# A change to a kernel

A Trainium2 kernel in raw Bass. Each change is traced through the code before it is run; then its result is given, and at the end why.

## The kernel

This version passes the check below. Parts that the changes do not touch are left out, as marked.

~~~python
import concourse.bass as bass
from concourse import mybir
from contextlib import ExitStack
F32 = mybir.dt.float32
F16 = mybir.dt.float16
I32 = mybir.dt.int32
ALU = mybir.AluOpType
ACT = mybir.ActivationFunctionType
AX = mybir.AxisListType
def gnn_stack_kernel(nc, a, out):
    B, N, F = a["x"].shape
    H = a["L0_gnn_W2"].shape[0]
# ... lines 13 to 28 left out
    XC = 512
    NXC = B * F // XC
    GX = XC // F
    ctx = ExitStack()
    with ctx:
        def sb(name, shape, dt=F32):
            return ctx.enter_context(nc.sbuf_tensor(name, shape, dt))
# ... lines 36 to 73 left out
        beta = sb("beta", [N, F])
# ... lines 75 to 85 left out
        var = sb("var", [N, B])
        dif = sb("dif", [N, B])
        msum = sb("msum", [N, B])
        std = sb("std", [N, B])
# ... lines 90 to 139 left out
        SLOT = (1, 2, 4, 5)
# ... lines 141 to 145 left out
        stat = acc[:, 2, GS * F:GS * F + 6 * F].rearrange("p (k f) -> p k f", f=F)
# ... lines 147 to 183 left out
        loads = [
# ... lines 185 to 190 left out
            (gamma[:, :], spread(a["L2_gnn_gamma"], F)), (beta[:, :], spread(a["L2_gnn_beta"], F)),
# ... lines 192 to 204 left out
        every = slice(0, B)
        halves = (slice(0, B // 2), slice(B // 2, B))
        most, last_ones = slice(0, 3 * B // 4), slice(3 * B // 4, B)
        def layernorm_std(act, n, cols=every):
            act.wait_ge(s_var64, n)
            nc.scalar.activation(std[:, cols], var[:, cols], ACT.Sqrt, bias=eps_col[:, 0:1], scale=1.0 / F)\
              .then_inc(s_std, 1)
        def layernorm_var(dve, n, cols=every):
            v = nc.vector
            m0, q0, m1, q1 = (bn6[:, cols, k] for k in (1, 2, 4, 5))
            v.tensor_tensor(msum[:, cols], m0, m1, ALU.add)
            v.tensor_tensor(dif[:, cols], m0, m1, ALU.subtract)
            v.tensor_tensor(var[:, cols], q0, q1, ALU.add).then_inc(s_lnstep, 1)
            dve.wait_ge(s_lnstep, 2 * n - 1)
            v.scalar_tensor_tensor(out=dif[:, cols], in0=dif[:, cols], scalar=F / 4.0, in1=dif[:, cols],
                                   op0=ALU.mult, op1=ALU.mult).then_inc(s_lnstep, 1)
            dve.wait_ge(s_lnstep, 2 * n)
            v.tensor_tensor(var[:, cols], var[:, cols], dif[:, cols], ALU.add).then_inc(s_var64, 1)
        def layernorm_rstd(dve, n, cols=every):
            v = nc.vector
            dve.wait_ge(s_std, n)
            v.reciprocal(rstd[:, cols], std[:, cols]).then_inc(s_rstd, 1)
            dve.wait_ge(s_rstd, n)
            v.scalar_tensor_tensor(out=nmr[:, cols], in0=msum[:, cols], scalar=-0.5, in1=rstd[:, cols],
                                   op0=ALU.mult, op1=ALU.mult).then_inc(s_ln, 1)
# ... lines 230 to 280 left out
        def unit(pair, first, count):
            return slots[:, pair * SU * SW:(pair + 1) * SU * SW].rearrange("p (t c) -> p t c", c=SW)[:, first:first + count, 0:H]
# ... lines 283 to 318 left out
        def pe_host_ranks(pe, g, p):
# ... lines 320 to 324 left out
            for q in range(GS):
                cols = slice(q * N, (q + 1) * N)
                nc.tensor.matmul(pA3[:, cols], rankT[:, cols], host[:, p, cols], start=False, stop=(q == GS - 1))
            for q in range(GS):
                cols = slice(q * N, (q + 1) * N)
                last = nc.tensor.matmul(pH[:, cols], host[:, p, cols], ident16[:, :], start=True, stop=True)
# ... lines 331 to 449 left out
        def act_rank(act, g, p, first, count):
            act.wait_ge(s_rank, g + 1)
            for t in range(first, first + count):
                last = nc.scalar.activation(rs[:, p, :, t, :], pA3[:, :].rearrange("p (q j) -> p q j", q=GS),
                                            ACT.Copy, bias=-float(t))
            if first + count == SC:
                last.then_inc(s_rs, 1)
        def act_rank_nodes(act, g):
            act.wait_ge(s_rkT, g + 1)
            act.wait_ge(s_first, g + 1)
            for q in range(GS):
                cols = slice(q * N, (q + 1) * N)
                last = nc.scalar.activation(rankT[:, cols], pA3[:, cols], ACT.Identity, bias=shift[:, q:q + 1])
# ... lines 463 to 510 left out
        def dve_rows(dve, g):
            v = nc.vector
            dve.wait_ge(s_dc, g + 1)
            v.scalar_tensor_tensor(out=over[:, :, :], in0=pSmall[:, 0:GS].unsqueeze(2).broadcast_to([N, GS, NC]),
                                   scalar=1.0 / SS, in1=cand[:, :].unsqueeze(1).broadcast_to([N, GS, NC]),
                                   op0=ALU.mult, op1=ALU.subtract).then_inc(s_nop, 1)
            v.tensor_scalar(degp[:, :], pSmall[:, 0:GS], float(SS - 1), None, ALU.add).then_inc(s_degp, 1)
            dve.wait_ge(s_nop, 9 * g + 1)
            v.tensor_scalar(rounded[:, :, :], over[:, :, :], 1.0 / SS, WHOLE, ALU.max, ALU.add).then_inc(s_nop, 1)
# ... lines 520 to 526 left out
        def dve_count_full(dve, g):
            v = nc.vector
            dve.wait_ge(s_nop, 9 * g + 3)
            v.tensor_reduce(nfull[:, :], over[:, :, :], AX.X, ALU.add).then_inc(s_nop, 1)
        def dve_own(dve, g):
            v = nc.vector
            dve.wait_ge(s_nop, 9 * g + 4)
            v.tensor_scalar(chunks[:, ds(g * GS, GS)], nfull[0:1, :], 1.0, None, ALU.add)
            v.tensor_scalar(own[:, :], nfull[:, :], float(SC), float(SC * MINC), ALU.mult, ALU.add).then_inc(s_nop, 1)
# ... lines 536 to 540 left out
        def dve_pieces(dve, g):
            v = nc.vector
            dve.wait_ge(s_nop, 9 * g + 6)
            v.tensor_scalar(least[:, :], left[:, :], float(SS - 1), -1.0, ALU.max, ALU.add).then_inc(s_nop, 1)
            dve.wait_ge(s_nop, 9 * g + 7)
            v.tensor_scalar(whole[:, :], least[:, :], 1.0 / SS, WHOLE, ALU.mult, ALU.add).then_inc(s_nop, 1)
            dve.wait_ge(s_nop, 9 * g + 8)
            v.tensor_scalar(pieces[:, :], whole[:, :], WHOLE, None, ALU.subtract).then_inc(s_pieces, 1)
        def dve_pads(dve, g, p):
            v = nc.vector
            dve.wait_ge(s_pieces, g + 1)
            v.scalar_tensor_tensor(out=pad[:, :], in0=pieces[:, :], scalar=-float(SS), in1=left[:, :],
                                   op0=ALU.mult, op1=ALU.add).then_inc(s_nop, 1)
        def dve_neg_pads(dve, g, p):
            v = nc.vector
            dve.wait_ge(s_nop, 9 * g + 9)
            v.tensor_scalar(neg_pad[:, p, :], pad[:, :], -float(SS - 1), 1.0 / SU, ALU.add, ALU.mult).then_inc(s_n, 1)
        def dve_first_rows(dve, g, p):
# ... lines 559 to 561 left out
            nc.vector.tensor_tensor(end[:, :], pSmall[:, 0:GS], pieces[:, :], ALU.add)
            nc.vector.scalar_tensor_tensor(out=shift[:, :], in0=pSmall[:, 0:GS], scalar=float(SS), in1=own[:, :],
                                           op0=ALU.mult, op1=ALU.subtract).then_inc(s_first, 1)
# ... lines 565 to 571 left out
        def dve_host_rows(dve, g, p):
            dve.wait_ge(s_from, g + 1)
            nc.vector.tensor_tensor(host[:, p, :], host[:, p, :], inside, ALU.mult).then_inc(s_host, 1)
# ... lines 575 to 587 left out
        def dve_half(k, q):
            sums = acc[:, q, :].rearrange("p (t h) -> p t h", t=SU)
            nc.vector.scalar_tensor_tensor(out=sums, in0=unit((q + k) % 2, 0, SU), scalar=0.0, in1=sums,
                                           op0=ALU.min, op1=ALU.add).then_inc(s_free[k], 1)
# ... lines 592 to 629 left out
        def dve_update(dve, b):
# ... lines 631 to 633 left out
            nc.vector.tensor_tensor(xb, pU, xb, ALU.add).then_inc(s_x0, 1)
# ... lines 635 to 641 left out
        def pool_sum(pool, b, g, q, total, first):
# ... lines 643 to 646 left out
            if not (known(b) and b == B - 1):
                pool.reg_add(first, total, 1)
                pool.wait_ge(s_D, first)
            else:
                pool.reg_add(first, total, B)
                pool.wait_ge(s_free[1], first)
            nc.gpsimd.tensor_tensor(acc[:, q, 0:2 * H], acc[:, q, 0:2 * H], acc[:, q, 2 * H:4 * H], ALU.add)
            shared = acc2[:, q % 2, :]
            nc.gpsimd.tensor_tensor(shared[:, 0:H], shared[:, 0:H], shared[:, H:2 * H], ALU.add).then_inc(s_half, 1)
            pool.wait_ge(s_half, b + 1)
            nc.gpsimd.tensor_tensor(hm2[:, q % 2, 0:H], shared[:, 0:H], shared[:, 2 * H:3 * H], ALU.add).then_inc(s_hm, 1)
        with nc.Block() as block:
# ... lines 659 to 730 left out
            def _(act):
# ... lines 732 to 734 left out
                nc.scalar.activation(std[:, 0:1], eps_col[:, 0:1], ACT.Sqrt)
# ... lines 736 to 786 left out
            def _(dve):
# ... lines 788 to 815 left out
                v.tensor_scalar(row_slots[0:1, :], row_i[0:1, :], -float(SS), None, ALU.mult)
                settled(v.tensor_scalar(cand[:, :], cand_i[:, :], float(SC) / SS, -1.0 / SS, ALU.mult, ALU.add))
# ... lines 818 to 827 left out
                settled(v.tensor_tensor(wac[0:F, 0:H], w1a[:, :], w1b[:, :], ALU.add))
                v.tensor_copy(wac[0:F, H:2 * H], w1b[:, :])
                settled(v.tensor_scalar(wac[:, 0:H], wac[:, 0:H], -1.0, None, ALU.mult))
# ... lines 831 to 839 left out
                settled(v.tensor_reduce(cnt_col[:, :], bank[1][:, 0:B], AX.X, ALU.add))
# ... lines 841 to 845 left out
                v.tensor_scalar(unscale[:, :], wexp[:, :], -(2.0 ** -8), None, ALU.mult)
                settled(v.reciprocal(wscale[:, :], wexp[:, :]))
                settled(v.tensor_scalar(wscale[:, :], wscale[:, :], 2.0 ** 8, None, ALU.mult))
                settled(v.tensor_scalar(wac[:, :], wac[:, :], wscale[0:F + 1, :], None, ALU.mult))
# ... lines 850 to 908 left out
            def _(pool):
# ... lines 910 to 937 left out
                first = pool.alloc_register("pool_next_difference")
# ... lines 939 to 941 left out
                def step(b, g, u, q, nxt, p, use):
                    if not (known(b) and b + 2 >= B):
                        pool_low(pool, b + 2, (q + 2) % GS)
                    pool_sum(pool, b, g, q, total, first)
# ... lines 946 to 970 left out
        with nc.Block() as block:
            @block.tensor
            def _(pe):
# ... lines 974 to 978 left out
                with pe.Fori(0, NI) as i:
                    for st in range(ST):
                        for u in range(2):
# ... lines 982 to 989 left out
                            for q in range(GS if st != 1 else 0):
                                cols = slice(q * N, (q + 1) * N)
                                if st == 0:
                                    last = nc.tensor.matmul(ps[0:F + 1, cols], h1[:, u, q, :],
                                                            adjT[:, ds((b0 + q) * N, N)], start=True, stop=True)
                                elif st in (3, 5):
                                    last = nc.tensor.matmul(ps[:, cols], msg[:, u, cols],
                                                            adjT[:, ds((b0 + q) * N, N)], start=True, stop=True)
                                elif st in (2, 4):
                                    w = l1w1 if st == 2 else l1w2
                                    last = nc.tensor.matmul(ps[:, cols], hid[:, u, cols], w[:, :], start=True, stop=True)
                                else:
                                    last = nc.tensor.matmul(ps[:, q * F:(q + 1) * F], hid[:, u, cols], l1wo[:, :],
# ... lines 1003 to 1030 left out
            def _(pool):
# ... lines 1032 to 1034 left out
                with pool.Fori(0, NI) as i:
                    for u in range(2):
                        pool.wait_ge(s_p1[u], ST * i + ST - 1)
                        adj_g = adjT[:, ds(grp(u, i) * GS * N, GS * N)].rearrange("p (q j) -> p q j", q=GS)
                        g.tensor_tensor(adj_g, adj_g, ident[:, :].unsqueeze(1).broadcast_to([N, GS, N]), ALU.add)
            @block.vector
            def _(dve):
# ... lines 1042 to 1047 left out
                def pair_stats(i, first, count):
                    for e in range(first, first + count):
                        last = stats(2 * GS * i + e)
                    return last
                def group_pair(i, before):
                    for st in (2, 4):
                        for u in range(2):
                            dve.wait_ge(s_p1[u], ST * i + st + 1)
                            bias = l1b1 if st == 2 else l1b2
                            nc.vector.tensor_tensor(
                                msg[:, u, :].rearrange("p (q d) -> p q d", q=GS),
                                l1_bank(u, st)[:, :].rearrange("p (q d) -> p q d", q=GS),
                                bias[:, :].unsqueeze(1).broadcast_to([N, GS, D1]), ALU.add).then_inc(s_c1[u], 1)
# ... lines 1061 to 1068 left out
                    for u in range(2):
                        dve.wait_ge(s_p1[u], ST * i + ST)
                        nc.vector.tensor_tensor(up3[u], l1_bank(u, ST - 1)[:, 0:GS * F].rearrange("p (q f) -> p q f", q=GS),
                                                l1bo[:, :].unsqueeze(1).broadcast_to([N, GS, F]), ALU.add)\
                          .then_inc(s_c1[u], 1)
                    for u in range(2):
                        dve.wait_ge(s_c1[u], ST * i + ST)
                        nc.vector.tensor_tensor(up3[u], up3[u],
                                                nm[:, ds(GS * grp(u, i), GS)].unsqueeze(2).broadcast_to([N, GS, F]),
                                                ALU.mult).then_inc(s_t1[u], 1)
                    for u in range(2):
                        xg = x[:, ds(GS * grp(u, i) * F, GS * F)]
                        dve.wait_ge(s_t1[u], 2 * i + 1)
                        nc.vector.tensor_tensor(xg, xg, upd[:, u, :], ALU.add).then_inc(s_t1[u], 1)
# ... lines 1083 to 1111 left out
        with nc.Block() as block:
            @block.tensor
            def _(pe):
                def neighbours(i, u):
                    pe.wait_ge(s_hn2[u], i + 1)
                    for q in range(GS):
                        odd = q % 2
                        first = (SLOT[q] - 1 + odd) * F
                        last = nc.tensor.matmul(bank[4 * u][:, (q // 2) * N:(q // 2 + 1) * N],
                                                hn[:, u, first:first + 2 * F],
# ... lines 1122 to 1144 left out
                    for q in range(GS):
                        norm_graph(s_hn2[u], u, GS * u, q, q == GS - 1)
                layernorm_std(act, 6, last_ones)
                act.wait_ge(s_ln, 6)
                with act.Fori(0, NI - 1) as i:
                    for u in range(2):
                        act.wait_ge(s_agg2[u], i + 1)
                        for q in range(GS):
                            norm_graph(s_hn2[u], u, GS * grp(u, i + 1), q, q == GS - 1)
            @block.vector
            def _(dve):
                v = nc.vector
                dve.wait_ge(s_bn1, NI)
                layernorm_var(dve, 6, last_ones)
                layernorm_rstd(dve, 6, last_ones)
                def copy_sums(i, u):
                    dve.wait_ge(s_agg2[u], i + 1)
                    v.tensor_copy(msg[:, u, 0:2 * N], bank[4 * u][:, 0:2 * N]).then_inc(s_aggs2[u], 1)
                def write_y(i, u):
                    b0 = GS * grp(u, i)
                    dve.wait_ge(s_lin2[u], i + 1)
                    v.tensor_tensor(y[:, ds(b0 * F, GS * F)].rearrange("p (q f) -> p q f", q=GS),
                                    bank[4 * u + 1][:, 0:GS * F].rearrange("p (q f) -> p q f", q=GS),
                                    l2b[:, :].unsqueeze(1).broadcast_to([N, GS, F]), ALU.add).then_inc(s_y2[u], 1)
                def stats_y(i, u):
                    b0 = GS * grp(u, i)
                    dve.wait_ge(s_y2[u], i + 1)
                    for q in range(GS):
                        last = v.bn_stats(bn6[:, ds(b0 + q, 1), :].rearrange("p a t -> p (a t)"),
                                          y[:, ds((b0 + q) * F, F)])
                    return last
                def pair(i):
                    for u in range(2):
                        ahead = following(i, u)
                        if ahead is not None:
                            copy_sums(*ahead)
                        before = preceding(i, u)
                        if before is not None:
                            stats_y(*before)
                        write_y(i, u)
                copy_sums(0, 0)
                pairs(dve, pair)
                stats_y(NI - 1, 1).then_inc(s_sq, 1)
                m0, q0, m1, q1 = (bn6[:, :, k] for k in (1, 2, 4, 5))
                dve.wait_ge(s_sq, 1)
                v.tensor_tensor(dif[:, :], m0, m0, ALU.mult)
                v.tensor_tensor(msum[:, :], m1, m1, ALU.mult)
                v.tensor_tensor(var[:, :], q0, q1, ALU.add).then_inc(s_sq, 1)
                dve.wait_ge(s_sq, 2)
                v.tensor_tensor(dif[:, :], dif[:, :], msum[:, :], ALU.add).then_inc(s_sq, 1)
                dve.wait_ge(s_sq, 3)
                v.scalar_tensor_tensor(out=ss[:, :], in0=dif[:, :], scalar=F / 2.0, in1=var[:, :],
                                       op0=ALU.mult, op1=ALU.add).then_inc(s_sq, 1)
        s_nrm = sem("row_norms_ready")
        s_y = [sem(f"y_chunk_normalised{k}") for k in range(2)]
        s_cutmask = sem("block_mask_step")
        s_ms = sem("y_masked_sums_made")
        s_blk = sem("own_blocks_cut")
        s_tot = sem("blocks_added_up")
        s_vb = sem("batchnorm_step")
        s_mean = sem("batchnorm_mean_ready")
        s_d = [sem(f"y_chunk_centred{k}") for k in range(2)]
        s_dq = sem("y_chunk_squared")
        s_dms = sem("y_square_chunk_summed")
        s_var = sem("batchnorm_std_ready")
        s_ya = sem("y_chunk_scaled")
        s_yb = sem("y_chunk_shifted")
        s_yc = sem("y_chunk_masked_relu")
        s_xn = sem("x_updated_layer2")
        s_bn2 = sem("layer3_stats_made")
        s_hn3 = [sem(f"l3_h_normalised{u}") for u in range(2)]
        s_agg3 = [sem(f"l3_neighbours_summed{u}") for u in range(2)]
        s_aggs3 = [sem(f"l3_neighbour_sums_copied{u}") for u in range(2)]
        s_lin3 = [sem(f"l3_hidden_made{u}") for u in range(2)]
        s_tanh = [sem(f"l3_tanh_made{u}") for u in range(2)]
        s_dh = [sem(f"l3_product_made{u}") for u in range(2)]
        s_xb = [sem(f"l3_x_with_bias_made{u}") for u in range(2)]
        s_new = [sem(f"l3_x_updated{u}") for u in range(2)]
        s_out = [sem(f"stored{u}") for u in range(2)]
        s_lnq = sem("l3_scales_step")
# ... lines 1225 to 1234 stand in the diff
        def xc(c):
            return x[:, ds(c * XC, XC)]
        def g3(ap):
            return ap.rearrange("p (g f) -> p g f", f=F)
        def per_graph(t, c):
# ... lines 1240 to 1250 stand in the diff
            v.tensor_tensor(xc(c), xc(c), yc(c), ALU.add).then_inc(s_xn, 1)
            dve.wait_ge(s_xn, c + 1)
# ... lines 1253 to 1265 stand in the diff
            dve.wait_ge(s_lnq, 6 * k + 1)
            v.tensor_scalar(var[:, cols], var[:, cols], 1.0 / F, EPS, ALU.mult, ALU.add)
            v.scalar_tensor_tensor(out=dif[:, cols], in0=dif[:, cols], scalar=0.25, in1=dif[:, cols],
                                   op0=ALU.mult, op1=ALU.mult).then_inc(s_lnq, 1)
            dve.wait_ge(s_lnq, 6 * k + 2)
# ... lines 1271 to 1277 stand in the diff
            dve.wait_ge(s_lnq, 6 * k + 4)
            v.tensor_tensor(error, error, var[:, cols], ALU.mult).then_inc(s_lnq, 1)
            dve.wait_ge(s_lnq, 6 * k + 5)
            v.scalar_tensor_tensor(out=rstd[:, cols], in0=error, scalar=1.5, in1=root, op0=ALU.add, op1=ALU.mult)             .then_inc(s_lnq, 1)
# ... lines 1282 to 1295 stand in the diff
                dve.wait_ge(s_agg3[u], i + 1)
                v.tensor_copy(msg[:, u, :], bank[4 * u][:, :]).then_inc(s_aggs3[u], 1)
            def update(i, u):
                if i > 0:
                    dve.wait_ge(s_out[u], 16 * i)
                v.tensor_tensor(upd[:, u, :].rearrange("p (q f) -> p q f", q=GS),
                                x[:, ds(GS * grp(u, i) * F, GS * F)].rearrange("p (q f) -> p q f", q=GS),
                                l3b2[:, :].unsqueeze(1).broadcast_to([N, GS, F]), ALU.add).then_inc(s_xb[u], 1)
                dve.wait_ge(s_dh[u], i + 1)
                dve.wait_ge(s_xb[u], i + 1)
# ... lines 1306 to 1318 stand in the diff
                if i > 0:
# ... lines 1320 to 1332 stand in the diff
                act.wait_ge(s_yb, c + 1)
                for b in range(c * GX + half * GX // 2, c * GX + (half + 1) * GX // 2):
                    yb = y[:, b * F:(b + 1) * F]
                    last = act.activation(yb, yb, ACT.Relu, scale=nm[:, b:b + 1])
                last.then_inc(s_yc, 1)
            def norm_group(i, u):
                if u == 0 and i % QC == 0:
                    act.wait_ge(s_ln3, i // QC + 1)
                for q in range(GS):
                    norm_graph(s_hn3[u], u, GS * grp(u, i), q, q == GS - 1)
            nc.scalar.activation(cnt_col[:, 0:1], eps_col[:, 0:1], ACT.Tanh)
            for c in range(LEAD - 1):
                masked_relu(c, 0)
                masked_relu(c, 1)
            norm_group(0, 0)
            norm_group(0, 1)
            masked_relu(LEAD - 1, 0)
            masked_relu(LEAD - 1, 1)
            for i in range(NI):
                for u in range(2):
                    if i + 1 < NI:
                        act.wait_ge(s_agg3[u], i + 1)
                        norm_group(i + 1, u)
                    act.wait_ge(s_lin3[u], i + 1)
                    nc.scalar.activation(hid[:, u, 0:2 * N], bank[4 * u + 1][:, 0:2 * N], ACT.Tanh,
                                         bias=l3b1[:, 0:1]).then_inc(s_tanh[u], 1)
                    if i + LEAD < NXC:
                        masked_relu(i + LEAD, u)
        def normalise(eng, ops, k):
            with eng.Fori(0, NXC // 2) as n:
                c = 2 * n + k
                ops.tensor_tensor(g3(yc(c)), g3(yc(c)), per_graph(ss, c), ALU.mult).then_inc(s_y[k], 1)
        def centre(eng, ops, k):
            with eng.Fori(0, NXC // 2) as n:
                c = 2 * n + k
                ops.tensor_tensor(g3(yc(c)), g3(yc(c)), per_feature(stat[:, 1, :]), ALU.subtract).then_inc(s_d[k], 1)
        with nc.Block() as block:
            @block.tensor
            def _(pe):
                for c in range(NXC):
                    pe.wait_ge(s_y[c % 2], c // 2 + 1)
                    last = nc.tensor.matmul(bank[0][0:GX, :], nm[:, c * GX:(c + 1) * GX], y[:, c * XC:(c + 1) * XC],
                                            start=(c == 0), stop=(c == NXC - 1))
                last.then_inc(s_ms, 1)
                pe.wait_ge(s_blk, 1)
                nc.tensor.matmul(bank[1][:, :], ones[0:GX, :], blk, start=True, stop=True).then_inc(s_tot, 1)
                for c in range(NXC):
                    pe.wait_ge(s_dq, c + 1)
                    nc.tensor.matmul(bank[2][0:GX, :], nm[:, c * GX:(c + 1) * GX], tmp[:, 2 + c % 2, :],
                                     start=(c == 0), stop=(c == NXC - 1)).then_inc(s_dms, 1)
                pe.wait_ge(s_blk, 2)
                nc.tensor.matmul(bank[3][:, :], ones[0:GX, :], blk, start=True, stop=True).then_inc(s_tot, 1)
                def neighbours(i, u):
                    pe.wait_ge(s_hn3[u], i + 1)
                    ps = bank[4 * u]
                    for q in range(GS):
                        odd = q % 2
                        first = (SLOT[q] - 1 + odd) * F
                        nc.tensor.matmul(ps[:, (q // 2) * N:(q // 2 + 1) * N], hn[:, u, first:first + 2 * F],
                                         adjT[:, ds((GS * grp(u, i) + q) * N, N)], start=(odd == 0), stop=(odd == 1))
                    for t in range(GS // 2):
                        first = SLOT[2 * t] * F
                        last = nc.tensor.transpose(ps[:, (2 + t) * N:(3 + t) * N], hn[:, u, first:first + 2 * F],
                                                   ident[:, :])
                    last.then_inc(s_agg3[u], 1)
                def hidden(i, u):
                    pe.wait_ge(s_aggs3[u], i + 1)
                    nc.tensor.matmul(bank[4 * u + 1][:, 0:2 * N], l3wb[:, :], msg[:, u, 0:2 * N], start=True, stop=False)
                    nc.tensor.matmul(bank[4 * u + 1][:, 0:2 * N], l3wa[:, :], msg[:, u, 2 * N:4 * N],
                                     start=False, stop=True).then_inc(s_lin3[u], 1)
                def product(i, u):
                    pe.wait_ge(s_tanh[u], i + 1)
                    if not (known(i) and i == 0):
                        pe.wait_ge(s_new[u], i)
                    for t in range(GS // 2):
                        last = nc.tensor.matmul(bank[4 * u + 2][:, t * 2 * F:(t + 1) * 2 * F],
                                                hid[:, u, t * N:(t + 1) * N], l3w2[:, :], start=True, stop=True)
                    last.then_inc(s_dh[u], 1)
                def pair(i):
                    for u in range(2):
                        ahead, behind = following(i, u), preceding(i, u)
                        if ahead is not None:
                            neighbours(*ahead)
                        hidden(i, u)
                        if behind is not None:
                            product(*behind)
                neighbours(0, 0)
                pairs(pe, pair)
                product(NI - 1, 1)
            @block.vector
            def _(dve):
                v = nc.vector
                steps = [0]
                def settled(ins):
                    steps[0] += 1
                    ins.then_inc(s_vb, 1)
                    dve.wait_ge(s_vb, steps[0])
                dve.wait_ge(s_nrm, 1)
                settled(v.tensor_scalar(ss[:, :], ss[:, :], 1e-12, None, ALU.max))
                settled(v.reciprocal(ss[:, :], ss[:, :]))
                normalise(dve, v, 0)
                dve.wait_ge(s_ms, 1)
                dve.wait_ge(s_cutmask, 3)
                v.tensor_tensor(blk, bank[0][0:GX, :], block_mask, ALU.mult).then_inc(s_blk, 1)
                dve.wait_ge(s_tot, 1)
                settled(v.tensor_reduce(stat[:, 0, :], bank[1][:, :].rearrange("p (g f) -> p f g", f=F), AX.X, ALU.add))
                v.tensor_scalar(stat[:, 1, :], stat[:, 0, :], rcnt[:, :], None, ALU.mult).then_inc(s_mean, 1)
                dve.wait_ge(s_mean, 1)
                centre(dve, v, 0)
                dve.wait_ge(s_dms, NXC)
                v.tensor_tensor(blk, bank[2][0:GX, :], block_mask, ALU.mult).then_inc(s_blk, 1)
                dve.wait_ge(s_tot, 2)
                settled(v.tensor_reduce(stat[:, 2, :], bank[3][:, :].rearrange("p (g f) -> p f g", f=F), AX.X, ALU.add))
                settled(v.tensor_scalar(stat[:, 3, :], stat[:, 2, :], rcnt[:, :], None, ALU.mult))
                dve.wait_ge(s_var, 1)
                settled(v.reciprocal(stat[:, 5, :], stat[:, 4, :]))
                settled(v.tensor_tensor(stat[:, 5, :], stat[:, 5, :], gamma[:, :], ALU.mult))
                fold_in(dve)
            @block.scalar
            def _(act):
                act.activation(ss[:, :], ss[:, :], ACT.Sqrt).then_inc(s_nrm, 1)
                for c in range(NXC):
                    act.wait_ge(s_d[c % 2], c // 2 + 1)
                    if c >= 2:
                        act.wait_ge(s_dms, c - 1)
                    act.activation(tmp[:, 2 + c % 2, :], yc(c), ACT.Square).then_inc(s_dq, 1)
                act.wait_ge(s_vb, 5)
                act.activation(stat[:, 4, :], stat[:, 3, :], ACT.Sqrt, bias=eps_col[:, 0:1]).then_inc(s_var, 1)
                fold_in_act(act)
            @block.gpsimd
            def _(pool):
                g = nc.gpsimd
                g.memset(block_mask, 1.0).then_inc(s_cutmask, 1)
                pool.wait_ge(s_cutmask, 1)
                g.affine_select(out=block_mask, in_=block_mask, compare_op=ALU.is_ge, fill=0.0,
                                base=0, pattern=[[1, XC]], channel_multiplier=-F).then_inc(s_cutmask, 1)
                pool.wait_ge(s_cutmask, 2)
                g.affine_select(out=block_mask, in_=block_mask, compare_op=ALU.is_ge, fill=0.0,
                                base=F - 1, pattern=[[-1, XC]], channel_multiplier=F).then_inc(s_cutmask, 1)
                pool.wait_ge(s_vb, 2)
# ... lines 1473 to 1479 stand in the diff
                    for u in range(2):
                        sp.wait_ge(s_new[u], i + 1)
                        sp.dma_start(out_v[:, ds(GS * grp(u, i), GS), :],
                                     upd[:, u, :].rearrange("p (q f) -> p q f", q=GS)).then_inc(s_out[u], 16)
                for u in range(2):
                    sp.wait_ge(s_out[u], 16 * NI)
_INS = ["x", "adj", "nodemask", "L0_gnn_W1", "L0_gnn_b1", "L0_gnn_W2", "L0_gnn_b2",
        "L1_gnn_W0", "L1_gnn_b0", "L1_gnn_W1", "L1_gnn_b1", "L1_gnn_W2", "L1_gnn_b2",
        "L1_gnn_Wout", "L1_gnn_bout", "L2_gnn_weight", "L2_gnn_bias", "L2_gnn_gamma",
        "L2_gnn_beta", "L3_gnn_W1", "L3_gnn_b1", "L3_gnn_W2", "L3_gnn_b2"]
_OUTS = [((128, 128, 64), "float32")]
def kernel(**inputs):
    import numpy as _np
    import concourse.bacc as _bacc
    from concourse import mybir as _mybir
    from concourse.bass_utils import run_bass_kernel_spmd as _run
    nc = _bacc.Bacc("TRN2", target_bir_lowering=False, num_devices=1)
    arrays, args = {}, {}
    for name in _INS:
        v = _np.ascontiguousarray(inputs[name])
        arrays[f"in_{name}_dram"] = v
        args[name] = nc.dram_tensor(f"in_{name}_dram", v.shape, _mybir.dt.from_np(v.dtype), kind="ExternalInput").ap()
    outs = [nc.dram_tensor(f"out_{i}_dram", s, _mybir.dt.from_np(_np.dtype(d)), kind="ExternalOutput").ap()
            for i, (s, d) in enumerate(_OUTS)]
    gnn_stack_kernel(nc, args, outs[0])
    r = _run(nc, [arrays], core_ids=[0])
    return r.results[0]["out_0_dram"]
~~~

## The check

Each version is built for the chip and then run in the instruction-level simulator with its race detector on. The run must end, and the outputs must be finite and agree with the reference within bounds. A version can fail by a data race, a semaphore race, a deadlock, NaN or inf, wrong values, a read of memory that it has not written, or a refusal by the build. The simulator fills memory that was never written with NaN and refuses most reads of bytes that still belong to an earlier tile.

## Change 1, to the kernel above

~~~diff
--- before.py
+++ after.py
@@ -1225,10 +1225,10 @@
         s_ln3 = sem("l3_scales_ready")
         s_minus = sem("minus_half_set")
         s_root = sem("inverse_root_estimated")
-        minus_half = sb("minus_half", [N, 4 * GX])
         LEAD = 6
-        QC = 4
-        QG = QC * GX
+        QC = 3
+        NB = (NXC + QC - 1) // QC
+        minus_half = sb("minus_half", [N, QC * GX])
         blk, block_mask = tmp[0:GX, 0, :], tmp[0:GX, 1, :]
         def yc(c):
             return y[:, ds(c * XC, XC)]
@@ -1240,11 +1240,11 @@
             return t[:, ds(c * GX, GX)].unsqueeze(2).broadcast_to([N, GX, F])
         def per_feature(t):
             return t.unsqueeze(1).broadcast_to([N, GX, F])
-        def scale_and_shift(dve, c):
-            v = nc.vector
-            v.tensor_tensor(g3(yc(c)), g3(yc(c)), per_feature(stat[:, 5, :]), ALU.mult).then_inc(s_ya, 1)
-            dve.wait_ge(s_ya, c + 1)
-            v.tensor_tensor(g3(yc(c)), g3(yc(c)), per_feature(beta[:, :]), ALU.add).then_inc(s_yb, 1)
+        def scale_chunk(c):
+            nc.vector.tensor_tensor(g3(yc(c)), g3(yc(c)), per_feature(stat[:, 5, :]), ALU.mult).then_inc(s_ya, 1)
+        def shift_chunk(pool, c):
+            pool.wait_ge(s_ya, c + 1)
+            nc.gpsimd.tensor_tensor(g3(yc(c)), g3(yc(c)), per_feature(beta[:, :]), ALU.add).then_inc(s_yb, 1)
         def add_to_x(dve, c):
             v = nc.vector
             dve.wait_ge(s_yc, 2 * c + 2)
@@ -1253,13 +1253,13 @@
             for e in range(GX):
                 last = stats(c * GX + e)
             last.then_inc(s_bn2, 1)
-            if c % QC == QC - 1:
-                variances(dve, c // QC)
+        def batch(k):
+            return slice(k * QC * GX, min((k + 1) * QC, NXC) * GX)
         def variances(dve, k):
             v = nc.vector
-            cols = slice(k * QG, (k + 1) * QG)
+            cols = batch(k)
             m0, q0, m1, q1 = (bn6[:, cols, t] for t in (1, 2, 4, 5))
-            dve.wait_ge(s_bn2, QC * k + QC)
+            dve.wait_ge(s_bn2, min(QC * k + QC, NXC))
             v.tensor_tensor(msum[:, cols], m0, m1, ALU.add)
             v.tensor_tensor(var[:, cols], q0, q1, ALU.add)
             v.tensor_tensor(dif[:, cols], m0, m1, ALU.subtract).then_inc(s_lnq, 1)
@@ -1271,7 +1271,7 @@
             v.tensor_tensor(var[:, cols], var[:, cols], dif[:, cols], ALU.add).then_inc(s_lnq, 1)
         def scales(dve, k):
             v = nc.vector
-            cols = slice(k * QG, (k + 1) * QG)
+            cols = batch(k)
             root, error = std[:, cols], dif[:, cols]
             dve.wait_ge(s_root, k + 1)
             v.scalar_tensor_tensor(out=error, in0=root, scalar=-0.5, in1=root, op0=ALU.mult, op1=ALU.mult)             .then_inc(s_lnq, 1)
@@ -1282,14 +1282,24 @@
             dve.wait_ge(s_lnq, 6 * k + 6)
             v.scalar_tensor_tensor(out=nmr[:, cols], in0=msum[:, cols], scalar=-0.5, in1=rstd[:, cols],
                                    op0=ALU.mult, op1=ALU.mult).then_inc(s_ln3, 1)
-        def inverse_roots(pool):
+        def shifts_and_roots(pool):
             g = nc.gpsimd
+            def shifts(first, past):
+                for c in range(first, past):
+                    shift_chunk(pool, c)
+            def inverse_root(k):
+                cols = batch(k)
+                pool.wait_ge(s_lnq, 6 * k + 3)
+                g.tensor_tensor(std[:, cols], var[:, cols], minus_half[:, 0:cols.stop - cols.start], ALU.pow)\
+                 .then_inc(s_root, 1)
             g.memset(minus_half[:, :], -0.5).then_inc(s_minus, 1)
             pool.wait_ge(s_minus, 1)
-            for k in range(NXC // QC):
-                cols = slice(k * QG, (k + 1) * QG)
-                pool.wait_ge(s_lnq, 6 * k + 3)
-                g.tensor_tensor(std[:, cols], var[:, cols], minus_half[:, :], ALU.pow).then_inc(s_root, 1)
+            shifts(0, LEAD - 1)
+            inverse_root(0)
+            shifts(LEAD - 1, LEAD + 2)
+            for k in range(1, NB):
+                inverse_root(k)
+                shifts(min(QC * k + LEAD - 1, NXC), min(QC * k + QC + LEAD - 1, NXC))
         def fold_in(dve):
             v = nc.vector
             def copy_sums(i, u):
@@ -1306,13 +1316,14 @@
                 v.tensor_tensor(upd[:, u, :], bank[4 * u + 2][:, 0:GS * F], upd[:, u, :], ALU.add)\
                  .then_inc(s_new[u], 1)
             for c in range(3):
-                scale_and_shift(dve, c)
+                scale_chunk(c)
             for c in range(LEAD - 1):
                 add_to_x(dve, c)
-                if c + 3 <= LEAD:
-                    scale_and_shift(dve, c + 3)
                 if c == QC - 1:
-                    scales(dve, 0)
+                    variances(dve, 0)
+                if c + 3 <= LEAD + 1:
+                    scale_chunk(c + 3)
+            scales(dve, 0)
             copy_sums(0, 0)
             for i in range(NI):
                 copy_sums(i, 1)
@@ -1320,13 +1331,16 @@
                     update(i - 1, 1)
                 if i + LEAD - 1 < NXC:
                     add_to_x(dve, i + LEAD - 1)
+                if (i + 2) % QC == 0 and (i + 2) // QC < NB:
+                    scales(dve, (i + 2) // QC)
+                last = i + LEAD - 1
+                if last == NXC - 1 or (last < NXC and last % QC == QC - 1):
+                    variances(dve, last // QC)
                 if i + 1 < NI:
                     copy_sums(i + 1, 0)
                 update(i, 0)
-                if i + LEAD - 1 < NXC and (i + LEAD - 1) % QC == QC - 1:
-                    scales(dve, (i + LEAD - 1) // QC)
-                if i + LEAD + 1 < NXC:
-                    scale_and_shift(dve, i + LEAD + 1)
+                if i + LEAD + 2 < NXC:
+                    scale_chunk(i + LEAD + 2)
             update(NI - 1, 1)
         def fold_in_act(act):
             def masked_relu(c, half):
@@ -1473,7 +1487,7 @@
                 normalise(pool, g, 1)
                 pool.wait_ge(s_mean, 1)
                 centre(pool, g, 1)
-                inverse_roots(pool)
+                shifts_and_roots(pool)
             @block.sync
             def _(sp):
                 with sp.Fori(0, NI) as i:
~~~

### Trace

1. The diff, hunk by hunk.
 - `minus_half` moves below `QC` and shrinks to `[N, QC * GX]`. `QC` goes from 4 to 3, `NB` is new and `QG` is gone.
 - `scale_and_shift` splits: `scale_chunk` on Vector increments `s_ya`; `shift_chunk` on GpSimd waits on `s_ya`, reads `beta` and increments `s_yb`.
 - `add_to_x` no longer calls `variances`; `batch(k)` supplies the columns; the `s_bn2` target becomes `min(QC * k + QC, NXC)`.
 - `scales` takes its columns from `batch(k)`.
 - `inverse_roots` becomes `shifts_and_roots`, which interleaves chunk shifts with `std = var ** -0.5`.
 - The `fold_in` prologue and loop are reordered, for `s_ya`, `s_lnq`, `s_root`, `s_ln3`.
 - The GpSimd block calls the new function.

2. Constants. The output is (128, 128, 64), so B = 128 and F = 64. XC = 512 gives NXC = 16 and GX = 8. NB = 18 // 3 = 6. `batch(0)` is 0:24, `batch(4)` is 96:120 and `batch(5)` is 120:128, since min(18, 16) * 8 = 128. The batches tile 128 columns. `minus_half` has 24 columns, and the last use slices 0:8. Its 96 bytes replace 128, so space does not grow. The printed lines hold no remaining use of `QG`, `scale_and_shift` or `inverse_roots`.

3. NI is not printed. A `GS`-graph group for each of two `u`, and chunk-wise indexing in `masked_relu(i + LEAD, u)` and `norm_group`'s `i // QC`, fit eight graphs per i, so NI = 16 and GS = 4.

4. Vector order. Before the loop: scale 0, 1, 2; then c = 0..4 does `add_to_x(c)` and scale 3..7, because c + 3 <= 7 holds through c = 4; `variances(0)` comes at c = 2; `scales(0)` follows. In the loop scale i + 8 runs for i = 0..7, giving 8..15. All 16 chunks are scaled once, in ascending order, so `s_ya` equal to c + 1 does mean chunk c.

5. Do the `s_lnq` values still line up, since each batch must own 6k+1..6k+6 in turn? `variances(k)` makes three increments and `scales(k)` three.
 - `variances` in the loop: last = 5 (i = 0) is k = 1; 8 (i = 3) is 2; 11 (i = 6) is 3; 14 (i = 9) is 4; 15 (i = 10) is 5.
 - `scales` in the loop: i = 1, 4, 7, 10, 13 give k = 1..5; the bound `< NB` stops i = 16 and beyond.
 - At i = 10 both fire, and the `scales(4)` lines stand before `variances(5)`: 28, 29, 30, then 31, 32, 33.
 The order is v0 s0 v1 s1 … v4 s4 v5 s5, and only Vector increments. The counts match.

6. Does `variances` read finished statistics? `variances(1)` waits for `s_bn2` at 6, after `add_to_x(5)` at i = 0. `variances(5)` waits for 16, after `add_to_x(15)` at i = 10. `add_to_x` increments once per chunk, so neither wait is short nor out of reach.

7. Can GpSimd be in the wrong place in its queue? Its order is shifts 0..4, root 0, shifts 5..7, root 1, shifts 8..10, root 2, shifts 11..13, root 3, shifts 14, 15 (min(17, 16) = 16), root 4, nothing, root 5. Every chunk is shifted once.
 - Start: shift 4 needs scale 4, issued after `add_to_x(1)`, which needs only shift 1. Root 0 needs `variances(0)` after `add_to_x(2)`, which needs shift 2. `add_to_x(3)` and `add_to_x(4)` need shifts 3 and 4, ahead of root 0. `scales(0)` then finds its root.
 - Act: `masked_relu` 0..4, then `norm_group(0, 0)` waiting for `s_ln3` 1, then `masked_relu(5)` on shift 5. That shift follows root 0 and needs scale 5, done at c = 2.
 - First trip: `add_to_x(5)` needs shift 5, ahead of root 1; then `variances(1)` releases root 1. `scales(1)` is at i = 1.
 - Middle: root 3 sits behind shift 13, whose scale comes at the end of i = 5; `variances(3)` is at i = 6 after `add_to_x(11)`, with shift 11 ahead of root 3; `scales(3)` is at i = 7.
 - Late: shift 15 needs scale 15 from i = 7; root 4 needs `variances(4)` at i = 9; `scales(4)` waits at i = 10. Root 5 needs i = 10 and is used at i = 13.
 No pair waits on each other.

8. Act against the new batches. `norm_group(3, 0)` is issued at Act i = 2 and needs `s_ln3` 2, from Vector i = 1. Groups 6, 9, 12, 15 are issued at Act i = 5, 8, 11, 14 and need scales from Vector i = 4, 7, 10, 13. Act's `masked_relu(i + 6, u)` at trip i feeds `add_to_x(i + 6)` at Vector trip i + 1; it needs shift i + 6 and so scale i + 6, already issued since scale runs through i + 7 by the start of trip i. Between the two, `tanh` waits on `hidden`, which waits on `copy_sums(i, 1)`, standing at the head of Vector trip i. The loop closes.

9. Is the in-place chain on `y` ordered now that it crosses engines? Vector's scale increments `s_ya`; GpSimd waits c + 1, writes and increments `s_yb`; Act waits c + 1 and increments `s_yc` twice; `add_to_x` waits for 2c + 2. Each semaphore has one incrementing engine. Odd chunks were centred by GpSimd: `s_d` to Act, `s_dq` to TensorE, `s_dms` at 16 to Vector, all before the first scale. Act's square read is covered by the same chain. Ordered.

10. Who wrote `beta` for its new GpSimd reader? `loads` fills it by DMA in an earlier part; the completion wait lies in left-out lines. It is loaded beside `gamma`, and this use stands in the last of three later `nc.Block` sections. Only its reader's engine changes, and nothing printed rewrites it.

11. Other operand checks. The GpSimd add uses SBUF operands with the broadcast shape `centre(pool, g, 1)` uses there with `stat`. The Trainium skill says its cores may run ahead on consecutive instructions; between the memset of `minus_half` and pow `s_minus` is waited on, and each shift writes only its own chunk of `y`. `std` columns are written by GpSimd after `s_lnq` 6k+3 and read after `s_root` k + 1. `dif` as `error` uses only batch k's columns, so `variances(k + 1)` does not touch them.

12. Forecast: the riskiest new access is the GpSimd in-place shift of `y` between Vector and Act. It is closed by `pool.wait_ge(s_ya, c + 1)` and `act.wait_ge(s_yb, c + 1)`. Queue order and counts hold on first, middle and last trips, and the arithmetic is unchanged, so a pass is expected.

Verdict before the run: it passes the check (chance of passing: 88 in 100).

### Result

The version passed the check. It also gave the right result on a Trainium2 chip.

## Why change 1 passed

A near version deadlocked:

~~~text
DeadlockException: Deadlock detected!
simulate(): machine quiescent with 35 timeline(s) still parked — deadlock:
  core 0 I-10306: parked on SemWait { wait: SyncWait { sync_type: semaphore, id: 212, ant_name: Some("l3_neighbour_sums_copied0"), wait_mode: sem_ge_reg, wait_value: None, wait_reg: Some("PE_tmp_10260") }, receive_overhead_ns: 29 }
  core 0 I-10872: parked on SemWait { wait: SyncWait { sync_type: semaphore, id: 226, ant_name: Some("l3_scales_step"), wait_mode: sem_ge_imm, wait_value: Some(31), wait_reg: None }, receive_overhead_ns: 7 }
[cut]
~~~

From that version to this one:

~~~diff
--- before.py
+++ after.py
@@ -1254,6 +1254,4 @@
                 last = stats(c * GX + e)
             last.then_inc(s_bn2, 1)
-            if c % QC == QC - 1 or c == NXC - 1:
-                variances(dve, c // QC)
         def batch(k):
             return slice(k * QC * GX, min((k + 1) * QC, NXC) * GX)
@@ -1322,4 +1320,6 @@
             for c in range(LEAD - 1):
                 add_to_x(dve, c)
+                if c == QC - 1:
+                    variances(dve, 0)
                 if c + 3 <= LEAD + 1:
                     scale_chunk(c + 3)
@@ -1334,4 +1334,7 @@
                 if (i + 2) % QC == 0 and (i + 2) // QC < NB:
                     scales(dve, (i + 2) // QC)
+                last = i + LEAD - 1
+                if last == NXC - 1 or (last < NXC and last % QC == QC - 1):
+                    variances(dve, last // QC)
                 if i + 1 < NI:
                     copy_sums(i + 1, 0)
~~~

The easiest place to break is the shared counter `s_lnq`. Each batch k must own the values 6k+1 to 6k+6, three from `variances(k)` and three from `scales(k)`, so `variances(k)` must not start before `scales(k - 1)` has added its three. This rule is in the code: `dve.wait_ge(s_lnq, 6 * k + 1)` waits on an absolute count that only Vector raises.

With QC = 3 and 16 chunks, the last batch holds one chunk. On trip i = 10, `scales(4)` and `variances(5)` therefore fall together. Here the `scales` call stands above `variances(dve, last // QC)`, so `s_lnq` goes from 27 to 30, then `variances(5)` raises it to 31 and its wait passes.

In the near version `add_to_x(15)` itself called `variances(5)`, ahead of `scales(4)`. The counter stood at 27, rose to 28, and Vector waited for 6·5+1 = 31 with the missing three increments behind it on its own queue. The message prints exactly that: `l3_scales_step`, `wait_value: Some(31)`. The other printed wait, on `l3_neighbour_sums_copied0`, is likely TensorE waiting for a `copy_sums` call behind the stuck Vector.

Full batches finish in a later trip than the previous batch's `scales` (batch 1 after `scales(0)`, which stands before the loop), so only the short last batch exposes the order.

The trace in hindsight. Step 5 decided it: it found that both calls fire at i = 10 and counted 28 to 30, then 31 to 33, which the near run's wait for 31 confirms.

Step 8 is false in one phrase: "`hidden`, which waits on `copy_sums(i, 1)`" holds for u = 1 only. For u = 0 it is `copy_sums(i, 0)`, issued on the previous trip or before the loop, so the conclusion stands.

Step 3's NI = 16 and GS = 4, and step 10's wait for the `beta` load and its "three later `nc.Block` sections", rest on left-out lines. The pass settles that the run ends and that the simulator found no race on `beta`; the separate chip run gave the right result.

To carry over. When a batch size stops dividing the chunk count and stages share one counter with absolute wait values, list the increments in queue order at the short last batch, where two stages can fall in the same trip.
